# A change to a kernel

A Trainium2 kernel in raw Bass. Each change is traced through the code before it is run; then its result is given, and at the end why.

## The inputs

From the reference program:

~~~python
kernel_name = 'mk_adaln_d1_jaxref_r4_bd4b18'
~~~

The reference program's inputs, by name, type and shape:

~~~text
L0_attn_x: float32 [8, 1024, 256]
L0_attn_A: float32 [256, 256]
L0_attn_B: float32 [256, 256]
L0_attn_C: float32 [256, 256]
L0_attn_gamma: float32 [256]
L0_attn_beta: float32 [256]
L0_ffn_wf: float32 [256, 256]
L0_ffn_uf: float32 [256, 256]
L0_ffn_bf: float32 [256]
L0_ffn_wi: float32 [256, 256]
L0_ffn_ui: float32 [256, 256]
L0_ffn_bi: float32 [256]
L0_ffn_wc: float32 [256, 256]
L0_ffn_uc: float32 [256, 256]
L0_ffn_bc: float32 [256]
L0_ffn_wo: float32 [256, 256]
L0_ffn_uo: float32 [256, 256]
L0_ffn_bo: float32 [256]
L0_ffn_in_c: float32 [256]
L0_c: float32 [8, 256]
L0_wmod: float32 [256, 1536]
~~~

## The kernel

This version passes the check below. Parts that the changes do not touch are left out, as marked.

~~~python
import concourse.bass as bass
from concourse import mybir
from contextlib import ExitStack
class At:
    def __init__(self, i, c):
        self.i, self.c = i, c
    def lin(self, k, c0=0):
        c = k * self.c + c0
        return c if isinstance(self.i, int) else self.i * (2 * k) + c
    def half(self, k, back, c0=0):
        c = k * ((self.c - back) // 2) + c0
        return c if isinstance(self.i, int) else self.i * k + c
def adaln_kernel(nc, x, A, B, C, gamma, beta, wf, uf, bf, wi, ui, bi, wc, uc, bc, wo, uo, bo, in_c, cond, wmod, out):
# ... lines 14 to 19 left out
    P = 128
    NB, S, D = x.shape
    K = P // NB
    L = S // K
    H = D // P
    SKIP = 16
    PAIRS = L // 2
    SP0 = SKIP // 2
    RP1 = PAIRS - SP0
    W = 2 * D
    EPS = 1e-5
    TOL = 2.0 ** -18
    R1LAG = 5
    UNITS1 = PAIRS + 4
    EARLY = ["B", "A", "C"]
# ... lines 35 to 41 stand in the diff
    NT = L // TB
    HT = TB // 2
    POS = TB * K
    ML = 8
    XL = 10
    OL = XL + 9
    NU = NT * NB
    U0 = UNITS1 - RP1 - R1LAG
# ... lines 50 to 59 left out
    x_v = x.rearrange("b (k t) d -> (b k) (t d)", k=K)
    x_t = x.rearrange("b (k t) d -> b t k d", k=K)
    out_t = out.rearrange("b (k t) d -> b t k d", k=K)
# ... lines 63 to 67 left out
    with ctx:
        def sb(name, shape, dt=f32):
            return ctx.enter_context(nc.sbuf_tensor(name, shape, dt))
        def sem(name):
            return ctx.enter_context(nc.semaphore(name))
# ... lines 73 to 78 left out
        SPLIT = ["C", "wf", "wi", "wc", "uf", "ui", "uc", "wo"]
# ... lines 80 to 91 left out
        state = sb("state", [P, PAIRS * W])
        hsh = sb("hsh", [P, 2, H, NB, HT, K], f32r)
        hsl = sb("hsl", [P, 2, H, NB, HT, K], f32r)
        hs = sb("hs", [P, H, NB, 4, K])
# ... lines 96 to 111 left out
        pre = sb("pre", [P, D])
        h_skip = sb("h_skip", [P, D])
        h_end = sb("h_end", [P, D])
        stA = sb("stA", [P, 2, 2 * NB, 6])
        stB = sb("stB", [P, 2, 6])
        mvA = sb("mvA", [P, 2, 2])
# ... lines 118 to 122 left out
        ngA = sb("ngA", [P, 2])
# ... lines 124 to 133 left out
        mv, ve, rstd = mvA, veA, rstdA
        whi["B"], wlo["B"] = chi, clo
        ca1, sa = uvec[:, 0:D], uvec[:, D:W]
        hmT_hi, hmT_lo = (r[:, :, :, :].rearrange("p i m n -> p i (m n)") for r in (hi, lo))
        at = RAW * W
        raw = {n: state[:, at + i * W:at + (i + 1) * W].rearrange("p (m d) -> p m d", m=H) for i, n in enumerate(EARLY)}
        at += len(EARLY) * W
        for i, n in enumerate(LATE):
            raw[n] = wx[:, i, :].rearrange("p (m d) -> p m d", m=H)
        rows = wx[0:NB, len(LATE):len(LATE) + 2, :].rearrange("b i (j d) -> b (i j) d", j=2)
        shr = wx[0:NB, 0:2, :].rearrange("b i (j d) -> b (i j) d", j=2)[:, 0:3, :]
        bo_b = wx[0:NB, len(LATE) + 2, 0:D]
        wm = [state[:, at + 2 * j * W:at + 2 * (j + 1) * W].rearrange("p (k n) -> p k n", k=H) for j in range(3)]
        at += 6 * W
        gamma_b = state[0:NB, at:at + D]
        beta_b = state[0:NB, at + D:at + 2 * D]
        cn = state[0:NB, at + W:at + W + D]
        csig = state[0:NB, at + W + D:at + 2 * W]
        at += 2 * W
        scT = state[:, at:at + H * NB].rearrange("p (k b) -> p k b", k=H)
        scE = state[:, at + D:at + D + H * P].rearrange("p (k b n) -> p k b n", k=H, b=NB)
        at += W
        mods, signs, sizes = (state[0:NB, at + i * 4 * D:at + (i + 1) * 4 * D].rearrange("b (i d) -> b i d", i=4) for i in range(3))
        def bank(name):
            return ctx.enter_context(nc.psum_tensor(name, [P, 512], f32))
        psR, psC, psT, psF, psI, psG, psW, psO = (bank(n) for n in (
            "psR", "psC", "psT", "psF", "psI", "psG", "psW", "psO"))
        BANK = {"B": psI, "A": psG, "C": psI}
        LBANK = (psG, psI)
        q_ident = sem("q_ident")
        q_table = sem("q_table")
        q_w = {n: sem("q_w_" + n) for n in EARLY + LATE}
        q_wm = {n: sem("q_wm_" + n) for n in ("ca", "sa", "wm1", "wm2")}
        q_cond = sem("q_cond")
        q_bias = sem("q_bias")
# ... lines 169 to 181 left out
        q_colt = sem("q_colt")
# ... lines 183 to 203 left out
        a_T = sem("a_T")
        a_hT = sem("a_hT")
        a_hl = sem("a_hl")
        a_sc = sem("a_sc")
        a_B = sem("a_B")
        a_xb = sem("a_xb")
        a_r = sem("a_r")
        a_pre = sem("a_pre")
        a_tanh = sem("a_tanh")
        a_end = sem("a_end")
        s_x = [sem(f"s_xin{i}") for i in range(2)]
        s_tA = [sem(f"s_tA{i}") for i in range(2)]
        s_tW = [sem(f"s_tW{i}") for i in range(2)]
        s_tG = [sem(f"s_tG{i}") for i in range(2)]
        s_h = [sem(f"s_hin{i}") for i in range(3)]
        s_r = sem("s_r")
        s_pre = sem("s_pre")
        s_tanh = sem("s_tanh")
        s_hsh = sem("s_hsh")
        s_hsl = sem("s_hsl")
# ... lines 224 to 227 left out
        s_mvA = sem("s_mvA")
        s_veA = sem("s_veA")
        s_rA = sem("s_rA")
        s_ngA = sem("s_ngA")
        s_nA = sem("s_nA")
# ... lines 233 to 268 left out
        s_oz = sem("s_oz")
        s_fin = sem("s_fin")
        s_out = sem("s_out")
        k_diff = sem("k_diff")
        k_sum = sem("k_sum")
        k_flag = sem("k_flag")
        s_apart = sem("s_apart")
        of_start = [*q_w.values(), *q_wm.values(), q_cond, q_bias, q_wT, q_whi, q_wlo, q_lT, q_lhi, q_llo, q_sig,
                    q_silu, q_scTp, q_scT, q_mod, q_tab, q_col, q_colt, q_rowT, q_cb, q_rows, q_sbc, q_wob, q_wobr, q_wobd, q_gb, q_shr, q_shc, q_bias0,
                    *a_x, *a_xp, a_stats, a_mv, a_ve, a_rstd, a_tmp, a_h, *a_park, *a_park3, a_T, a_hT,
                    a_hl, a_sc, a_B, a_xb, a_r, a_pre, a_tanh, a_end]
        of_middle = [*s_x, *s_tA, *s_tW, *s_h, s_r, s_pre, s_tanh, s_hsh, s_hsl, s_skip, s_C, s_z, s_stA, s_mvA, s_veA, s_rA, s_ngA, s_nA,
                     s_zn, s_xg, s_zg, s_x1, s_stB, s_mvB, s_veB, s_rB, s_ngB, s_nB, s_xn, s_T, s_hi, s_lo, *s_gate,
                     s_f, s_i, s_g, s_fc, s_ig, s_c, s_chi, s_clo, k_diff, k_sum]
        of_end = [s_U, s_u, s_W, s_wx, s_ua, s_ot, s_ob, s_cl, s_Ul, s_uz, s_ub, s_oz, s_tL, s_fin, s_fp, *s_tG, k_flag, s_apart]
        r_over = sem("r_over")
# ... lines 285 to 291 stand in the diff
                if n < 2:
                    n = 0
                if n:
                    with eng.Fori(0, n) as i:
                        unit(At(i, a), a)
                        unit(At(i, a + 1), a + 1)
                for c in range(a + 2 * n, b):
                    unit(At(0, c), c)
        def pair1(v, ref, back):
            return v.lin(1, SP0 - back) if ref - back < RP1 else v.lin(1, -RP1 - back)
# ... lines 302 to 305 left out
        def row(p, off=0, n=W):
            return state[:, bass.ds(p * W + off, n)]
        def xb_of(t, m):
            return state[:, (t // 2) * W + m * D + (t % 2) * P:(t // 2) * W + m * D + (t % 2 + 1) * P]
        def pair_of(t, first):
            return t[:, :, :, first:first + 2, :].rearrange("p m b t k -> p m b (t k)")
        def by_chunk(t):
            return t.rearrange("p (b k) -> p b k", b=NB)
        def by_half(t):
            return t.rearrange("p (m b k) -> p m b k", m=H, b=NB)
        def tiles_of(n):
            b = n % NB
            return state[:, (n // NB) * HT * W:(n // NB + 1) * HT * W].rearrange("p (j b d) -> p j b d", j=2, b=NB)[:, :, b, :]
# ... lines 319 to 339 left out
        def rounds(eng, body, name):
            left = eng.alloc_register("rounds_" + name)
            eng.reg_mov(left, K)
            with eng.Fori(0, left) as r:
                body()
                eng.wait_ge(k_flag, 1)
                eng.reg_mov(left, eng.value_load(again[0:1, 0:1], min_val=0, max_val=K))
# ... lines 347 to 350 left out
        def _(sp):
            weights = dict(zip(("A", "B", "C", "wf", "wi", "wc", "uf", "ui", "uc", "wo", "uo"),
                               (A, B, C, wf, wi, wc, uf, ui, uc, wo, uo)))
            def load(what):
                if what == "cond":
                    sp.dma_start(cn, cond).then_inc(q_cond, 16)
                elif what == "ca":
                    sp.dma_start(wm[0][:, :, D:W], wmod_v[:, :, D:W]).then_inc(q_wm["ca"], 16)
                elif what == "sa":
                    sp.dma_start(wm[0][:, :, 0:D], wmod_v[:, :, 0:D]).then_inc(q_wm["sa"], 16)
                elif what in ("wm1", "wm2"):
                    j = int(what[2])
                    sp.dma_start(wm[j], wmod_v[:, :, j * W:(j + 1) * W]).then_inc(q_wm[what], 16)
                elif what[0] == "x":
                    i = int(what[1])
                    if i >= 6:
                        sp.wait_ge(a_tmp, 2 * (i - 5))
                    done = a_xp[i - 2] if 2 <= i < 6 else a_x[i % 2]
                    sp.dma_start(tile1(i), x_v[:, (SP0 + i) * W:(SP0 + i + 1) * W]).then_inc(done, 16)
                elif what == "bias":
                    for dst, src in ((bias[:, 0, :], bf), (bias[:, 1, :], bi), (bias[:, 2, :], bc), (c0[:, :], in_c)):
                        sp.dma_start(dst, src.rearrange("(m p) -> p m", p=P),
                                     allow_slow_non_contiguous=True).then_inc(q_bias, 16)
# ... lines 374 to 380 stand in the diff
            def unit1(v, ref):
                if has(ref, 8, PAIRS - 8):
                    sp.wait_ge(a_tmp, v.lin(2, -2))
                    p = pair1(v, ref, 0)
                    sp.dma_start(xin[:, ref % 2, :], x_v[:, bass.ds(p * W, W)]).then_inc(a_x[ref % 2], 16)
                if has(ref, 2, PAIRS):
                    sp.wait_ge(a_h, v.lin(2, -2))
# ... lines 388 to 390 left out
                for what in LOADS.get(ref, []):
# ... lines 392 to 432 left out
            def store(o):
                if o < LAST:
                    sp.wait_ge(s_fin, o + 1)
                elif o in ON_POOL:
# ... lines 437 to 442 left out
            def unit2(u):
# ... lines 444 to 451 left out
                for c, (_, _, _, at) in enumerate(CSEQ):
                    if c >= 5 and at == u + 2:
                        load_h(c)
                if has(u, ML + 1, NU - 2):
                    load_x(u - ML + 1)
                if u == XL:
                    sp.wait_ge(q_wobr, 1)
                    sp.dma_start(rows_d[:, 3, :], rows[:, 3, :]).then_inc(q_wobd, 16)
# ... lines 460 to 471 left out
            sp.reg_mov(left, K)
            with sp.Fori(0, left) as r:
                for what in FIRST:
                    load(what)
                walk(sp, RUNS1, unit1)
# ... lines 477 to 488 left out
                sp.reg_mov(left, sp.value_load(again[0:1, 0:1], min_val=0, max_val=K))
# ... lines 490 to 498 left out
        def _(pool):
            pool.memset(ident[:, :], 0.0).then_inc(q_ident, 1)
            pool.wait_ge(q_ident, 1)
            pool.affine_select(out=ident[:, :], in_=ident[:, :], compare_op=ALU.not_equal, fill=1.0, base=0,
                               pattern=[[-1, P]], channel_multiplier=1).then_inc(q_ident, 1)
            pool.memset(mhalf[:, :], -0.5).then_inc(q_ident, 1)
            pool.memset(ones[:, :], 1.0).then_inc(q_ident, 1)
            pool.memset(epst[:, :], EPS).then_inc(q_ident, 1)
            pool.memset(h_skip[:, :], 0.0).then_inc(q_ident, 1)
# ... lines 508 to 534 stand in the diff
                    pool.tensor_tensor(ve[:, :], mv[:, :, 1], epst[:, :], ALU.add).then_inc(a_ve, 1)
                    pool.wait_ge(a_ve, v.lin(1))
                    pool.tensor_tensor(rstd[:, :], ve[:, :], mhalf[:, :], ALU.pow).then_inc(a_rstd, 1)
                    if ref == 1:
                        pool.wait_ge(q_tab, 2)
                    for tt in range(2):
# ... lines 541 to 547 stand in the diff
            def low(p):
                pool.wait_ge(s_hsh, p + 1)
                j, t = p // 4 % 2, p % 4 * 2
                pool.tensor_tensor(pair_of(hsl[:, j], t), pair_of(hs, 2 * p % 4), pair_of(hsh[:, j], t).bitcast(f32),
                                   ALU.subtract).then_inc(s_hsl, 1)
            def xg_of(m):
                pool.wait_ge(s_x[m % 2], 32 * (m // 2 + 1))
                pool.wait_ge(s_tA[m % 2], 16 * (m // 2 + 1))
                xg = two(xin[:, m % 2, :])
                pool.tensor_tensor(xg, xg, both(tA[:, m % 2, D:W]), ALU.add).then_inc(s_xg, 1)
            def unit2(u):
                m, o = u - ML, u - OL
# ... lines 560 to 574 stand in the diff
                if has(o, 0, LAST):
                    pool.wait_ge(s_ot, o + 1)
# ... lines 577 to 582 stand in the diff
                if has(u, U0, PAIRS - U0) and u != ML:
                    if o >= 0:
                        pool.wait_ge(s_fin, o + 1)
                    elif norm:
                        pool.wait_ge(s_x1, m + 1)
                    low(u)
                if has(o + 1, 0, LAST):
                    if o >= 0:
# ... lines 591 to 594 left out
                    pool.tensor_tensor(t, t, uvec[:, :], ALU.add).then_inc(s_ua, 1)
                if norm:
                    pool.wait_ge(s_mvB, 2 * m + 2)
                    pool.tensor_tensor(veB[:, :], mvB[:, :, 1], epst[:, :], ALU.add).then_inc(s_veB, 1)
# ... lines 599 to 603 left out
                    pool.tensor_tensor(nmB[:, :], ngB[:, :], rstdB[:, :], ALU.mult).then_inc(s_nB, 1)
                if has(m, 1, NU - 2):
                    xg_of(m + 1)
            def last_outputs():
                pool.wait_ge(s_tL, 16 * 4)
                for i, o in enumerate(ON_POOL):
                    t = two(tanh_of(o))
                    pool.wait_ge(s_ot, LAST + TANHS.index(o) + 1)
                    pool.tensor_tensor(t, t, both(gb_of(o)), ALU.mult).then_inc(s_ob, 1)
                    pool.wait_ge(s_ob, LAST + i + 1)
                    pool.tensor_tensor(tiles_of(o), t, tiles_of(o), ALU.add).then_inc(s_fp, 1)
            def body():
                walk(pool, RUNS1, unit1)
# ... lines 617 to 621 left out
        def _(act):
# ... lines 623 to 625 left out
            def weight(name):
# ... lines 627 to 629 left out
                act.activation(dst[:, :, :], src, ACT.Copy).then_inc(q_whi, 1)
            def late(i):
                act.wait_ge(q_lT, i + 1)
                dst = whi[LATE[i]] if LATE[i] in whi else uoT
                act.activation(dst[:, :, :], LBANK[i % 2][:, :].rearrange("p (k d) -> p k d", k=H), ACT.Copy).then_inc(q_lhi, 1)
            def prepare():
                act.wait_ge(q_cond, 16)
                act.activation(csig, cn, ACT.Sigmoid).then_inc(q_sig, 1)
            def tanhs(v, tt):
# ... lines 639 to 644 stand in the diff
                if rec:
                    tanhs(v, 0)
                if ahead:
                    step(2 * p)
                if ref in LATE1:
                    late(LATE1[ref][0])
                if has(ref, 3, PAIRS):
                    act.wait_ge(a_T, v.lin(1, -2))
                    if ref >= 5:
                        act.wait_ge(a_B, v.lin(1, -4))
                    b = (ref - 3) % 2
# ... lines 656 to 661 stand in the diff
                if ref == 4:
                    act.wait_ge(q_mod, 4)
                    act.activation(mods[:, 2:4, :], psR[0:NB, :].rearrange("b (i d) -> b i d", i=2), ACT.Copy).then_inc(q_col, 1)
                if has(ref, 4, PAIRS):
                    act.wait_ge(a_B, v.lin(1, -3))
                    act.activation(row(pair1(v, ref, 4)), (psW, psO)[ref % 2][:, :], ACT.Copy).then_inc(a_xb, 1)
                if has(ref, 1, PAIRS):
                    act.wait_ge(a_rstd, v.lin(1))
                    for tt in range(2):
                        act.wait_ge(a_tmp, v.lin(2, tt - 1))
                        h = htok(ref - 1)[:, tt * D:(tt + 1) * D]
                        act.activation(h, h, ACT.Copy, scale=rstd[:, tt:tt + 1]).then_inc(a_sc, 1)
                if ref == 3:
                    act.wait_ge(q_mod, 3)
                    act.activation(mods[:, 0:2, :], psF[0:NB, :].rearrange("b (i d) -> b i d", i=2), ACT.Copy).then_inc(q_col, 1)
                if ref in (1, 3, 4):
                    weight({1: "B", 3: "A", 4: "C"}[ref])
# ... lines 679 to 684 stand in the diff
                    for m in range(H):
                        act.wait_ge(s_pre, 2 * t + m + 1)
                        act.activation(hs[:, m, :, t % 4, :], by_chunk(pre[:, m * P:(m + 1) * P]), ACT.Tanh).then_inc(s_tanh, 1)
                else:
                    act.wait_ge(s_pre, 2 * t + 2)
                    act.activation(hs[:, :, :, t % 4, :], by_half(pre[:, :]), ACT.Tanh).then_inc(s_tanh, H)
            def high(p):
# ... lines 692 to 694 left out
                j, t = p // 4 % 2, p % 4 * 2
                act.activation(pair_of(hsh[:, j], t), pair_of(hs, 2 * p % 4), ACT.Copy).then_inc(s_hsh, 1)
            def normal(dst, m, nm, rstd, done):
                for j in range(2):
                    act.activation(dst[:, j * D:(j + 1) * D], tiles_of(m)[:, j, :], ACT.Identity, bias=nm[:, j:j + 1],
                                   scale=rstd[:, j:j + 1]).then_inc(done, 1)
            def xn_of(m):
# ... lines 702 to 707 stand in the diff
                act.activation(ngB[:, :], mvB[:, :, 0], ACT.Copy, scale=-1.0).then_inc(s_ngB, 1)
            def hi_of(n):
                act.wait_ge(s_T, n + 1)
                if n == 0:
                    act.wait_ge(q_cb, 2)
                if n >= 2:
                    act.wait_ge(s_W, n - 1)
                for k in range(H):
                    act.activation(hi[:, n % 2, k, :], psT[:, k * POS:(k + 1) * POS], ACT.Copy,
                                   scale=cb1T[:, k, n % NB:n % NB + 1]).then_inc(s_hi, 1)
            def unit2(u):
                rec = has(u, U0, PAIRS - U0)
# ... lines 720 to 730 stand in the diff
                    act.wait_ge(s_c, n)
                    act.activation(chi[:, :, :], cst[:, :, :], ACT.Copy).then_inc(s_chi, 1)
                if has(o, 0, LAST):
                    act.wait_ge(s_ua, o + 1)
                    act.activation(wx[:, o % NWX, :], wx[:, o % NWX, :], ACT.Tanh).then_inc(s_ot, 1)
                if u == ML + 1:
# ... lines 737 to 745 stand in the diff
                if rec and u != ML + 1:
                    step(2 * u + 1)
                if u == ML:
                    for i, src in enumerate((psW[0:NB, :], psI[0:NB, 0:D])):
                        act.wait_ge(q_gb, 3 + i)
                        act.activation(shr[:, 2 * i:2 * i + 2 - i, :], src.rearrange("b (i d) -> b i d", d=D), ACT.Copy).then_inc(q_shr, 1)
                if has(n + 1, 1, NU - 1):
                    hi_of(n + 1)
                if rec and u != ML:
                    high(u)
                if has(n, NB, LAST) and n % NB == 0:
# ... lines 757 to 759 left out
                    act.activation(uvec[:, :], psO[:, :], ACT.Copy).then_inc(s_u, 1)
                if has(n, 0, NU):
# ... lines 762 to 765 left out
                    for i, (dst, src, fn, s) in enumerate(((psF[:, :], psF, ACT.Sigmoid, s_f), (psI[:, :], psI, ACT.Sigmoid, s_i),
                                                           (gg[:, :, :].rearrange("p m n -> p (m n)"), psG, ACT.Tanh, s_g))):
# ... lines 768 to 773 left out
            def last_outputs():
                act.wait_ge(s_ua, LAST)
                for j, src in enumerate((psF, psG)):
                    act.wait_ge(s_Ul, j + 1)
                    act.activation(uvec[:, j * D:(j + 1) * D], src[:, 0:D], ACT.Copy).then_inc(s_u, 1)
                for i, o in enumerate(TANHS):
# ... lines 780 to 785 left out
                    act.activation(tanh_of(o), src, ACT.Tanh).then_inc(s_ot, 1)
            def body():
                prepare()
                walk(act, RUNS1, unit1)
# ... lines 790 to 794 left out
        def _(dve):
# ... lines 796 to 798 left out
            def prepare():
                dve.wait_ge(q_sig, 1)
                dve.tensor_tensor(csig, cn, csig, ALU.mult).then_inc(q_silu, 1)
                dve.wait_ge(q_scTp, 1)
                dve.tensor_copy(scE, psR[:, 0:H * NB].rearrange("p (k b o) -> p k b o", k=H, o=1)
                                .broadcast_to([P, H, NB, K])).then_inc(q_scT, 1)
# ... lines 805 to 809 left out
                dve.tensor_scalar(ca1, psC[:, D:W], 1.0, None, ALU.add).then_inc(q_tab, 1)
# ... lines 811 to 815 left out
            def split_tables():
                dve.wait_ge(q_bias, 16 * 7)
# ... lines 818 to 832 left out
            def adds1(v, tt):
                p = v.lin(1, SP0 - R1LAG)
                for m in range(H):
                    dve.wait_ge(a_r, v.lin(4, -4 * R1LAG + 2 * tt + m + 1))
                    dve.tensor_tensor(pre[:, m * P:(m + 1) * P], (psR, psF)[m][:, 0:P], row(p, m * 2 * P + tt * P, P),
                                      ALU.add).then_inc(a_pre, 1)
            def unit1(v, ref):
                rec, norm, ahead = has(ref, R1LAG, RP1), has(ref, 1, PAIRS), ref >= RP1 + R1LAG
                p = ref - RP1 - R1LAG
# ... lines 842 to 852 left out
                if rec:
                    dve.wait_ge(a_xb, v.lin(1, 1 - R1LAG))
                    adds1(v, 0)
                if ahead:
                    if p == 0:
                        boundary()
                    dve.wait_ge(a_xb, RP1 + p + 1)
                    step(2 * p)
                if ref - 1 in LATE1:
                    late(LATE1[ref - 1][1])
                if norm:
# ... lines 864 to 877 left out
                    elif pair >= THREE:
                        dve.wait_ge(a_park[(ref - 1) % 2], v.half(16, 1, -8 * THREE))
                    for tt in range(2):
                        dve.wait_ge(a_mv, v.lin(2, tt - 1))
                        dve.scalar_tensor_tensor(halfw(dst, tt), halfw(src, tt), mv[:, tt, 0:1], ca1,
                                                 ALU.subtract, ALU.mult).then_inc(a_tmp, 1)
# ... lines 884 to 886 left out
                if rec:
                    adds1(v, 1)
                if ahead:
                    step(2 * p + 1)
                if ref in LATE1:
                    late(LATE1[ref][0])
                if has(ref, 3, PAIRS):
                    dve.wait_ge(a_hT, v.lin(1, -2))
                    b = (ref - 3) % 2
                    dve.tensor_tensor(hmT_lo[:, b, :], (psT, psC)[b][:, :], hmT_hi[:, b, :].bitcast(f32),
                                      ALU.subtract).then_inc(a_hl, 1)
# ... lines 898 to 900 left out
                    weight_low(0, "B")
                if ref == 5:
                    weight_low(1, "C")
                if ref == 9:
                    dve.wait_ge(q_rowT, 1)
                    dve.tensor_scalar(cb1T[:, :, :], psG[:, 0:H * NB].rearrange("p (m b) -> p m b", m=H), 1.0, None, ALU.add).then_inc(q_cb, 1)
                    dve.tensor_copy(sbT[:, :, :], psG[:, H * NB:2 * H * NB].rearrange("p (m b) -> p m b", m=H)).then_inc(q_cb, 1)
# ... lines 908 to 916 stand in the diff
                    for m in range(H):
                        dve.wait_ge(s_r, 2 * t + m + 1)
                        dve.tensor_tensor(pre[:, m * P:(m + 1) * P], (psR, psF)[m][:, 0:P], xb[:, m, :], ALU.add).then_inc(s_pre, 1)
                else:
                    dve.wait_ge(s_r, 2 * t + 2)
                    dve.tensor_tensor(pre[:, :].rearrange("p (m n) -> p m n", m=H),
                                      psR[:, 0:D].rearrange("p (m n) -> p m n", m=H), xb, ALU.add).then_inc(s_pre, H)
            def projected_tiles(c):
# ... lines 925 to 927 left out
                z = state[:, T * HT * W + (j * NB + b) * D:T * HT * W + (j * NB + b + 2) * D]
                dve.tensor_tensor(z, (psC, psO)[c % 2][:, :], hin[:, c % 3, :], ALU.add).then_inc(s_z, 1)
# ... lines 930 to 933 left out
            def mean_var(m):
                dve.wait_ge(s_stA, 2 * max(projected(m // NB, j, m % NB // 2 * 2) for j in range(2)))
                dve.wait_ge(s_nA, m)
                apart(dve)
                for j in range(2):
                    dve.bn_aggr(mvA[:, j, :], stA[:, m // NB % 2, 2 * (m % NB) + j, :]).then_inc(s_mvA, 1)
# ... lines 940 to 949 left out
            def scaled_rows(m):
                dve.wait_ge(s_zg, m + 1)
                dve.tensor_tensor(tiles_of(m), two(zn[:, :]), two(xin[:, m % 2, :]), ALU.add).then_inc(s_x1, 1)
            def unit2(u):
                rec = has(u, U0, PAIRS - U0)
                m, n, o = u - ML, u - XL, u - OL
                here = [c for c in range(len(CSEQ)) if CSEQ[c][3] == u]
# ... lines 957 to 963 stand in the diff
                if n == NU:
                    last_state()
                elif has(n - 1, 0, NU):
                    dve.wait_ge(s_i, 2 * n)
                    dve.wait_ge(s_g, 2 * n)
                    i2 = psI[:, :].rearrange("p (m n) -> p m n", m=H)
                    dve.tensor_tensor(i2, i2, gg[:, :, :], ALU.mult).then_inc(s_ig, 1)
# ... lines 971 to 976 left out
                    dve.tensor_tensor(cst[:, :, :], i2, gf[:, :, :], ALU.add).then_inc(s_c, 1)
                if has(m, 1, NU - 1) and m % NB:
                    mean_var(m)
                if u == ML:
                    projected_tiles(here[1])
                elif here:
# ... lines 983 to 987 left out
                    dve.tensor_tensor(clo[:, :, :], cst[:, :, :], chi[:, :, :].bitcast(f32), ALU.subtract).then_inc(s_clo, 1)
                if rec:
                    step(2 * u + 1)
                if u == SP0 - 1:
                    dve.wait_ge(s_tanh, 4 * SP0)
                    dve.tensor_copy(by_half(h_skip[:, :]), hs[:, :, :, (SKIP - 1) % 4, :]).then_inc(s_skip, 1)
                    projected_tiles(here[1])
# ... lines 995 to 1000 stand in the diff
                    dve.tensor_tensor(rows[:, 3, :], psG[0:NB, 0:D], bo_b, ALU.add).then_inc(q_wobr, 1)
                if has(n + 1, 0, NU):
                    dve.wait_ge(s_hi, 2 * n + 4)
                    for k in range(H):
                        dve.scalar_tensor_tensor(lo[:, (n + 1) % 2, k, :], psT[:, k * POS:(k + 1) * POS],
                                                 cb1T[:, k, (n + 1) % NB:(n + 1) % NB + 1],
                                                 hi[:, (n + 1) % 2, k, :].bitcast(f32), ALU.mult, ALU.subtract).then_inc(s_lo, 1)
                if u == XL - 1:
                    dve.wait_ge(q_shc, 1)
                    dve.tensor_tensor(biasT[:, :, :, :], psI[:, D:D + 3 * H * NB].rearrange("p (n m b) -> p n m b", n=3, m=H),
                                      bias[:, :, :].rearrange("p n (m o) -> p n m o", o=1).broadcast_to([P, 3, H, NB]),
                                      ALU.add).then_inc(q_bias0, 1)
                if has(m, 1, NU - 1):
                    scaled_rows(m)
                if has(o, 0, LAST):
                    dve.wait_ge(s_ob, o + 1)
                    dve.tensor_tensor(tiles_of(o), two(wx[:, o % NWX, :]), tiles_of(o), ALU.add).then_inc(s_fin, 1)
                if has(m, 1, NU - 1):
                    row_stats(m)
                if has(n, 0, NU):
# ... lines 1021 to 1024 left out
                    dve.tensor_tensor(gf[:, :, :], psF[:, :].rearrange("p (m n) -> p m n", m=H), prev, ALU.mult).then_inc(s_fc, 1)
                    dve.wait_ge(s_W, n + 1)
                    dve.wait_ge(s_tW[n % 2], 16 * (n // 2 + 1))
                    dve.tensor_tensor(two(sum_of(n)), two(sum_of(n) if n >= HELD else psW[:, :]), both(tW[:, n % 2, :]), ALU.add).then_inc(s_wx, 1)
                if u == PAIRS + 8:
                    dve.wait_ge(s_hsl, PAIRS)
                    dve.tensor_tensor(by_half(pre[:, :]), hs[:, :, :, (L - 1) % 4, :], by_half(h_end[:, :]), ALU.subtract).then_inc(k_diff, 1)
                    dve.wait_ge(k_diff, 1)
                    near = hs[:, 0, 0:4, :, :].rearrange("p b t k -> p (b t k)")
                    dve.tensor_scalar(near, pre[:, :], -TOL, None, ALU.is_ge).then_inc(k_diff, 1)
                    dve.wait_ge(k_diff, 2)
                    dve.scalar_tensor_tensor(pre[:, :], pre[:, :], TOL, near, ALU.is_le, ALU.mult).then_inc(k_diff, 1)
                    dve.wait_ge(k_diff, 3)
                    dve.reduce_sum(cnt[:, :], pre[:, :], AX.X).then_inc(k_diff, 1)
                if u == PAIRS + 9:
                    dve.wait_ge(k_sum, 1)
                    dve.tensor_scalar(miss[:, :], psT[0:1, 0:1], P * D - 0.5, float(K), ALU.is_lt, ALU.mult).then_inc(k_diff, 1)
                    dve.wait_ge(k_diff, 5)
                    dve.tensor_copy(again[:, :], miss[:, :]).then_inc(k_flag, 1)
            def last_state():
                for m in range(H):
# ... lines 1046 to 1048 left out
                    dve.tensor_tensor(i2, i2, gg[:, m, :], ALU.mult).then_inc(s_ig, 1)
# ... lines 1050 to 1052 left out
                    dve.tensor_tensor(cst[:, m, :], i2, gf[:, m, :], ALU.add).then_inc(s_cl, 1)
            def last_outputs():
                for j in range(2):
                    dve.wait_ge(s_u, NT + j)
                    half = slice(j * D, (j + 1) * D)
                    for o in TANHS[0:4]:
                        last = dve.tensor_tensor(tanh_of(o)[:, half], uvec[:, half], sum_of(o)[:, half], ALU.add)
                        if j:
                            last.then_inc(s_uz, 1)
                dve.wait_ge(s_tL, 16 * 4)
                for i, o in enumerate(o for o in range(LAST, NU) if o not in ON_POOL):
                    t = two(tanh_of(o))
                    dve.wait_ge(s_ot, LAST + TANHS.index(o) + 1)
                    dve.tensor_tensor(t, t, both(gb_of(o)), ALU.mult).then_inc(s_oz, 1)
                    dve.wait_ge(s_oz, i + 1)
                    dve.tensor_tensor(tiles_of(o), t, tiles_of(o), ALU.add).then_inc(s_fin, 1)
# ... lines 1069 to 1074 stand in the diff
                    unit2(u)
                last_outputs()
            rounds(dve, body, "dve")
        @block.tensor
        def _(pe):
            pe.wait_ge(q_ident, 7)
            def table(what, ps, first):
                pe.wait_ge(q_wm[what], 16)
# ... lines 1083 to 1092 left out
            def batch_columns():
                pe.wait_ge(q_col, 2)
                pe.wait_ge(q_whi, 2)
                for i in range(2):
                    for m in range(H):
                        at = (i * H + m) * NB
                        last = pe.transpose(psG[:, at:at + NB], mods[:, 2 - i, m * P:(m + 1) * P], ident[0:NB, 0:NB])
# ... lines 1100 to 1112 left out
            def late(i):
                if i == 0:
                    pe.wait_ge(q_cb, 2)
                elif i == 1:
# ... lines 1117 to 1131 left out
            def recur1(v, tt, first):
                for k in range(H):
                    if not first:
                        pe.wait_ge(a_tanh, v.lin(4, -4 * R1LAG + 2 * tt - 1 + k))
                    for m in range(H):
                        if k == 0 and m == 1 and not first:
                            pe.wait_ge(a_pre, v.lin(4, -4 * R1LAG + 2 * tt))
                        ins = pe.matmul((psR, psF)[m][:, 0:P], AT[:, k, m * P:(m + 1) * P], hs[:, k, :, 1 - tt, :],
                                        start=(k == 0), stop=(k == H - 1), skip_group_check=True)
                        if k == H - 1:
                            ins.then_inc(a_r, 1)
            def unit1(v, ref):
                rec, ahead = has(ref, R1LAG, RP1), ref >= RP1 + R1LAG
                p = ref - RP1 - R1LAG
                if ahead:
                    step(2 * p)
                if ref in LATE1:
                    late(LATE1[ref][0])
# ... lines 1150 to 1156 stand in the diff
                    if not has(ref, back, PAIRS):
                        return
                    if first == 0:
                        if ref == back:
                            pe.wait_ge(q_whi, 1)
                            pe.wait_ge(q_wlo, 1)
                        elif ref > back + 1:
                            pe.wait_ge(a_xb, v.lin(1, -1 - back))
                        pe.wait_ge(a_hT, v.lin(1, 1 - back))
                        pe.wait_ge(a_hl, v.lin(1, 1 - back))
# ... lines 1167 to 1173 left out
                    if end == 3 * H * H:
                        last.then_inc(a_B, 1)
                times_b(4, 0, 8)
                if rec:
                    recur1(v, 1, False)
                if ahead:
                    step(2 * p + 1)
                times_b(4, 8, 3 * H * H)
                if has(ref, 2, PAIRS):
                    if ref >= 4:
                        pe.wait_ge(a_hT, v.lin(1, -3))
                        pe.wait_ge(a_hl, v.lin(1, -3))
# ... lines 1186 to 1196 left out
                if ref == 4:
                    weight("C")
                if ref == 8:
                    batch_columns()
                if ref in LATE1:
                    late(LATE1[ref][1])
            def step(t):
# ... lines 1204 to 1210 stand in the diff
                        if separate and k == 0 and m == 1 and t > 0:
                            pe.wait_ge(s_pre, 2 * t)
                        ps = (psR, psF)[m][:, 0:P] if separate else psR[:, m * P:(m + 1) * P]
                        ins = pe.matmul(ps, AT[:, k, m * P:(m + 1) * P], hs[:, k, :, (t - 1) % 4, :],
                                        start=(k == 0 and (separate or m == 0)),
                                        stop=(k == H - 1 and (separate or m == H - 1)), skip_group_check=True)
                        if k == H - 1 and separate:
                            ins.then_inc(s_r, 1)
                if not separate:
                    ins.then_inc(s_r, H)
# ... lines 1221 to 1241 left out
            def split3(ps, name, xhi, xlo, start, stop, at=0, columns=POS):
                n = 0
                for m in range(H):
                    for k in range(H):
                        for w, xx in ((whi, xhi), (whi, xlo), (wlo, xhi)):
                            n += 1
                            last = pe.matmul(ps[:, at + m * columns:at + (m + 1) * columns],
# ... lines 1249 to 1281 left out
            def times_wo(n):
# ... lines 1283 to 1290 left out
                for j in range(2):
                    c = 0
                    for k in range(H):
                        for h, w in ((hi, whi), (hi, wlo), (lo, whi)):
                            c += 1
                            last = pe.matmul(ps[:, j * D:(j + 1) * D], h[:, n % 2, k, j * P:(j + 1) * P], w["wo"][:, k, :],
# ... lines 1297 to 1306 left out
            def shift_wo():
# ... lines 1308 to 1310 left out
                pe.wait_ge(a_xb, PAIRS)
                n = 0
                for k in range(H):
                    for s, w in ((sbT_hi, whi), (sbT_hi, wlo), (sbT_lo, whi)):
                        n += 1
                        last = pe.matmul(psG[0:NB, 0:D], s[:, k, :], w["wo"][:, k, :], start=(n == 1), stop=(n == 3 * H))
# ... lines 1317 to 1326 left out
            def shift_columns():
                pe.wait_ge(q_shr, 2)
                for i in range(3):
                    for m in range(H):
                        at = D + (i * H + m) * NB
                        last = pe.transpose(psI[:, at:at + NB], shr[:, i, m * P:(m + 1) * P], ident[0:NB, 0:NB])
                last.then_inc(q_shc, 1)
            def unit2(u):
                n = u - XL
                x, rec = has(n, 0, NU), has(u, U0, PAIRS - U0)
                here = [c for c in range(len(CSEQ)) if CSEQ[c][3] == u]
                if u == ML:
                    project(here[0])
                if rec:
                    step(2 * u)
                if u == ML:
                    project(here[1])
                    shift_row(1)
                elif here:
# ... lines 1346 to 1349 left out
                if rec:
                    step(2 * u + 1)
                if u == ML - 1:
# ... lines 1353 to 1355 left out
                if u == ML:
# ... lines 1357 to 1389 left out
            def body():
                prepare()
                walk(pe, RUNS1, unit1)
# ... lines 1393 to 1415 left out
~~~

## The check

Each version is built for the chip and then run in the instruction-level simulator with its race detector on. The run must end, and the outputs must be finite and agree with the reference within bounds. A version can fail by a data race, a semaphore race, a deadlock, NaN or inf, wrong values, a read of memory that it has not written, or a refusal by the build. The simulator fills memory that was never written with NaN and refuses most reads of bytes that still belong to an earlier tile.

## Change 1, to the kernel above

~~~diff
--- before.py
+++ after.py
@@ -35,7 +35,8 @@
     LATE = ["wf", "wi", "wc", "uf", "ui", "uc", "wo", "uo"]
     FIRST = ["cond", "ca", "x0", "sa", "B", "x1", "x2", "wm1", "A", "x3", "wm2", "x4", "C", "x5"]
     LOADS = {3: ["bias"], 4: ["x6"], 5: ["x7", "wf"], 6: ["wi"], 7: ["wc"], 8: ["uf"], 9: ["ui"], 10: ["uc"],
-             11: ["wo"], 12: ["uo"], 13: ["tabs"]}
+             11: ["wo"], 12: ["uo"], 26: ["tabs"]}
+    PEELED = 18
     RAW = 12
     THREE = 8
     TB = 16
@@ -285,7 +286,7 @@
         r_next = sem("r_next")
         def ranges(cuts, end):
             return list(zip(cuts, cuts[1:] + [end]))
-        RUNS1 = ranges([*range(max(LOADS) + 2), *range(RP1, UNITS1)], UNITS1)
+        RUNS1 = ranges([*range(PEELED), *range(RP1, UNITS1)], UNITS1)
         def walk(eng, runs, unit):
             for a, b in runs:
                 n = (b - a) // 2
@@ -374,7 +375,7 @@
                     for dst, src in ((gamma_b, gamma), (beta_b, beta), (bo_b, bo)):
                         sp.dma_start(dst, src.rearrange("(o n) -> o n", o=1).broadcast_to([NB, D])).then_inc(q_bias, 16)
                 elif what == "tabs":
-                    sp.wait_ge(q_colt, 8)
+                    sp.wait_ge(q_colt, 12)
                     sp.dma_start(rows_d[:, 0:3, :], rows[:, 0:3, :]).then_inc(q_rows, 16)
                 else:
                     sp.dma_start(raw[what], weights[what].rearrange("(m p) d -> p m d", p=P)).then_inc(q_w[what], 16)
@@ -508,27 +509,26 @@
             pool.memset(c0z[:, :, :], 0.0).then_inc(q_ident, 1)
             pool.wait_ge(q_ident, 7)
             def tables(i):
-                given = mods[:, 0:4:3, :]
+                g = i % 2
+                given, sign, size = mods[:, 3 * g, :], signs[:, g, :], sizes[:, g, :]
                 if i == 0:
                     pool.wait_ge(q_col, 2)
-                    pool.tensor_scalar(signs[:, 0:2, :], given, 0.0, 2.0, ALU.is_ge, ALU.mult).then_inc(q_colt, 1)
-                elif i == 1:
-                    pool.wait_ge(q_colt, 1)
-                    pool.tensor_scalar(signs[:, 0:2, :], signs[:, 0:2, :], -1.0, None, ALU.add).then_inc(q_colt, 1)
-                elif i == 2:
-                    pool.wait_ge(q_colt, 2)
-                    pool.tensor_tensor(sizes[:, 0:2, :], signs[:, 0:2, :], given, ALU.mult).then_inc(q_colt, 1)
-                elif i == 3:
-                    pool.wait_ge(q_colt, 3)
-                    pool.tensor_scalar(sizes[:, 0:2, :], sizes[:, 0:2, :], 0.25, None, ALU.max).then_inc(q_colt, 1)
-                elif i == 4:
-                    pool.wait_ge(q_colt, 4)
-                    pool.tensor_tensor(sizes[:, 0, :], sizes[:, 0, :], signs[:, 0, :], ALU.mult).then_inc(q_colt, 1)
-                    pool.tensor_tensor(rows[:, 2, :], sizes[:, 1, :], signs[:, 1, :], ALU.mult).then_inc(q_colt, 1)
+                elif i == 10:
+                    pool.wait_ge(q_bias, 16 * 7)
+                if i >= 2:
+                    pool.wait_ge(q_colt, i - 1)
+                if i < 2:
+                    pool.tensor_scalar(sign, given, 0.0, 2.0, ALU.is_ge, ALU.mult).then_inc(q_colt, 1)
+                elif i < 4:
+                    pool.tensor_scalar(sign, sign, -1.0, None, ALU.add).then_inc(q_colt, 1)
+                elif i < 6:
+                    pool.tensor_tensor(size, sign, given, ALU.mult).then_inc(q_colt, 1)
+                elif i < 8:
+                    pool.tensor_scalar(size, size, 0.25, None, ALU.max).then_inc(q_colt, 1)
+                elif i < 10:
+                    pool.tensor_tensor((size, rows[:, 2, :])[g], size, sign, ALU.mult).then_inc(q_colt, 1)
                 else:
-                    pool.wait_ge(q_bias, 16 * 7)
-                    pool.wait_ge(q_colt, 6)
-                    pool.tensor_tensor(rows[:, i - 5, :], sizes[:, 0, :], (gamma_b, beta_b)[i - 5], ALU.mult).then_inc(q_colt, 1)
+                    pool.tensor_tensor(rows[:, g, :], sizes[:, 0, :], (gamma_b, beta_b)[g], ALU.mult).then_inc(q_colt, 1)
             def unit1(v, ref):
                 if has(ref, 1, PAIRS):
                     pool.wait_ge(a_mv, v.lin(2))
@@ -541,7 +541,7 @@
                         pool.wait_ge(a_sc, v.lin(2, tt - 1))
                         h = htok(ref - 1)[:, tt * D:(tt + 1) * D]
                         pool.tensor_tensor(h, h, sa, ALU.add).then_inc(a_h, 1)
-                if 6 <= ref < 13:
+                if 6 <= ref < 18:
                     tables(ref - 6)
                 if ref >= RP1 + R1LAG:
                     low(ref - RP1 - R1LAG)
@@ -560,15 +560,14 @@
                 norm = has(m, 0, NU)
                 if u == ML:
                     xg_of(0)
-                if u == ML + 1:
-                    low(ML)
-                    xg_of(1)
                 if norm:
                     pool.wait_ge(s_mvA, 2 * m + 2)
                     pool.tensor_tensor(veA[:, :], mvA[:, :, 1], epst[:, :], ALU.add).then_inc(s_veA, 1)
                     pool.wait_ge(s_veA, m + 1)
                     pool.wait_ge(s_zn, 2 * m)
                     pool.tensor_tensor(rstdA[:, :], veA[:, :], mhalf[:, :], ALU.pow).then_inc(s_rA, 1)
+                    if u == ML + 1:
+                        low(ML)
                     pool.wait_ge(s_rA, m + 1)
                     pool.wait_ge(s_ngA, m + 1)
                     pool.tensor_tensor(nmA[:, :], ngA[:, :], rstdA[:, :], ALU.mult).then_inc(s_nA, 1)
@@ -577,6 +576,8 @@
                     pool.wait_ge(s_tG[o % 2], 16 * (o // 2 + 1))
                     t = two(wx[:, o % NWX, :])
                     pool.tensor_tensor(t, t, both(gb_of(o)), ALU.mult).then_inc(s_ob, 1)
+                if u == ML + 1:
+                    xg_of(1)
                 if norm:
                     pool.wait_ge(s_zn, 2 * m + 2)
                     pool.tensor_tensor(two(zn[:, :]), two(zn[:, :]), both(tA[:, m % 2, 0:D]), ALU.mult).then_inc(s_zg, 1)
@@ -639,6 +640,9 @@
                 for m in range(H):
                     act.wait_ge(a_pre, v.lin(4, -4 * R1LAG + 2 * tt + m + 1))
                     act.activation(hs[:, m, :, tt, :], by_chunk(pre[:, m * P:(m + 1) * P]), ACT.Tanh).then_inc(a_tanh, 1)
+            def starts():
+                for m in range(H):
+                    act.activation(hs[:, m, :, 3, 1:K], by_chunk(pre[:, m * P:(m + 1) * P])[:, :, 0:K - 1], ACT.Tanh).then_inc(a_end, 1)
             def unit1(v, ref):
                 rec, ahead = has(ref, R1LAG, RP1), ref >= RP1 + R1LAG
                 p = ref - RP1 - R1LAG
@@ -656,6 +660,8 @@
                     act.activation(hmT_hi[:, b, :], (psT, psC)[b][:, :], ACT.Copy).then_inc(a_hT, 1)
                 if rec:
                     tanhs(v, 1)
+                if ref == RP1 + R1LAG - 1:
+                    starts()
                 if ahead:
                     step(2 * p + 1)
                     high(p)
@@ -679,6 +685,8 @@
                 if ref in LATE1:
                     late(LATE1[ref][1])
             def step(t):
+                if t == 1:
+                    act.wait_ge(a_end, 5)
                 if t >= 4:
                     act.wait_ge(s_hsl, (t - 4) // 2 + 1)
                 if t < 2 * XL:
@@ -702,6 +710,10 @@
                 act.wait_ge(s_nB, m + 1)
                 act.wait_ge(s_T, m)
                 normal(xn2, m, nmB, rstdB, s_xn)
+            def ngA_of(m):
+                act.wait_ge(s_mvA, 2 * m + 2)
+                act.wait_ge(s_nA, m)
+                act.activation(ngA[:, :], mvA[:, :, 0], ACT.Copy, scale=-1.0).then_inc(s_ngA, 1)
             def ng_of(m):
                 act.wait_ge(s_mvB, 2 * m + 2)
                 act.wait_ge(s_nB, m)
@@ -720,11 +732,12 @@
                 m, n, o = u - ML, u - XL, u - OL
                 if u == ML + 1:
                     ng_of(0)
-                    xn_of(0)
                 if rec:
                     step(2 * u)
                 if u == ML + 1:
+                    xn_of(0)
                     high(ML)
+                    ngA_of(1)
                 if has(m - 1, 1, NU - 1):
                     xn_of(m - 1)
                 if has(n - 1, 0, NU) and (n - 1) % NB < NB - 1:
@@ -737,9 +750,8 @@
                     step(2 * u + 1)
                     hi_of(0)
                 if has(m, 0, NU):
-                    act.wait_ge(s_mvA, 2 * m + 2)
-                    act.wait_ge(s_nA, m)
-                    act.activation(ngA[:, :], mvA[:, :, 0], ACT.Copy, scale=-1.0).then_inc(s_ngA, 1)
+                    if m != 1:
+                        ngA_of(m)
                     act.wait_ge(s_nA, m + 1)
                     act.wait_ge(s_x1, m)
                     normal(zn, m, nmA, rstdA, s_zn)
@@ -908,9 +920,6 @@
             def boundary():
                 dve.wait_ge(a_tanh, 4 * RP1)
                 dve.tensor_copy(by_half(h_end[:, :]), hs[:, :, :, 1, :]).then_inc(a_end, 1)
-                dve.wait_ge(a_end, 2)
-                dve.tensor_copy(hs[:, :, :, 3, 1:K], by_half(h_end[:, :])[:, :, :, 0:K - 1]).then_inc(a_end, 1)
-                dve.memset(hs[:, :, :, 3, 0:1], 0.0).then_inc(a_end, 1)
             def step(t):
                 xb = state[:, (t // 2) * W:(t // 2 + 1) * W].rearrange("p (m t n) -> p m t n", m=H, t=2)[:, :, t % 2, :]
                 if t < 2 * XL:
@@ -957,7 +966,7 @@
                 if u == ML:
                     projected_tiles(here[0])
                     mean_var(0)
-                if rec:
+                if rec and u != ML + 1:
                     step(2 * u)
                 if u == ML - 1:
                     split_tables()
@@ -995,6 +1004,7 @@
                 if u == ML:
                     scaled_rows(0)
                     row_stats(0)
+                    step(2 * u + 2)
                     projected_tiles(here[2])
                 if u == ML + 1:
                     dve.wait_ge(q_gb, 1)
@@ -1069,6 +1079,7 @@
             def body():
                 prepare()
                 dve.tensor_copy(hs[:, :, :, 1, :], by_half(h_skip[:, :])).then_inc(a_end, 1)
+                dve.memset(hs[:, :, :, 3, 0:1], 0.0).then_inc(a_end, 1)
                 walk(dve, RUNS1, unit1)
                 dve.wait_ge(a_xb, PAIRS)
                 for u in range(U0, UNITS2):
@@ -1150,7 +1161,7 @@
                 if rec:
                     if ref == R1LAG:
                         pe.wait_ge(q_col, 2)
-                        pe.wait_ge(a_end, 1)
+                        pe.wait_ge(a_end, 2)
                         pe.wait_ge(q_whi, 2)
                     recur1(v, 0, ref == R1LAG)
                 def times_b(back, first, end):
@@ -1204,7 +1215,7 @@
                 separate = t < 2 * XL
                 for k in range(H):
                     if t == 0:
-                        pe.wait_ge(a_end, 4)
+                        pe.wait_ge(a_end, 3 + k)
                     else:
                         pe.wait_ge(s_tanh, 2 * t - 1 + k)
                     for m in range(H):
~~~

### Trace

1. Hunks in order.
- LOADS: "tabs" moves from unit 13 to 26. `PEELED = 18` is new.
- RUNS1: the cuts become `range(PEELED)` and `range(RP1, UNITS1)`.
- SP "tabs": `q_colt` threshold 8 to 12.
- Pool `tables`: seven calls become twelve, on mods, signs, sizes and rows. The guard becomes `6 <= ref < 18`.
- Pool unit2: `low(ML)` and `xg_of(1)` move later (hsl, xin, s_xg).
- ACT: new `starts()` writes `hs[:, m, :, 3, 1:K]` from `pre` with a_end. `step(1)` waits `a_end >= 5`. `ngA_of(1)` moves earlier, and `xn_of(0)` moves after `step(2 * u)`.
- DVE: boundary loses its slot-3 copy and memset. The memset goes to body. `step(2 * ML + 2)` moves into unit ML.
- PE: a_end thresholds become 2, and 3 + k.

2. Sizes. A PSUM bank of 512 columns is copied into a row of W, so W = 512, D = 256, H = 2. `psT[:, k * POS:...]` fills one bank, so POS = 256, K = 16, NB = 8. The table area of `state` starts at 12W, then 3W for raw (15W), 6W for wm (21W), 2W for gamma/beta/cn/csig (23W), W for scT/scE (24W), and 6W for mods, signs and sizes (30W). PAIRS is therefore at least 30. L is a multiple of 16, so PAIRS is at least 32 and RP1 at least 24, with SP0 = 8. PAIRS = 32 is used below; it gives UNITS1 = 36 and U0 = 7.

3. Which units are peeled? `ranges` zips cuts with the next cut. The old cuts 0..14 then 24 gave (14,24), so units 0..13 were peeled. The new cuts 0..17 then 24 give (17,24), with n = 3. `Fori(0, 3)` runs `unit(At(i, 17), 17)` and `unit(At(i, 18), 18)`, and then unit 23 follows. Peeled units are 0..16 only; ref 17 is a loop body covering units 17, 19 and 21.

4. Does table work fall in that body? The guard `6 <= ref < 18` admits ref 17, so `tables(11)` is emitted inside the loop and runs three times. Its wait is `q_colt >= 10`, and increments take q_colt to 12, 13, 14. SP at unit 26 waits for 12 after `a_h >= 50`, so count and rewrite do not block it. Re-running would be harmless only if its inputs stay.

5. Who writes the inputs? `tables(11)` reads `beta_b = state[0:NB, 21W + D : 21W + 2D]` and `sizes` at 28W. ACT in unit v writes `row(pair1(v, ref, 4))`, with `v.lin(1, SP0 - back)` = v + 4. In unit 17 that is row 21, all partitions and all W columns, which covers gamma_b and beta_b.

6. Could Pool in unit 17 read beta before that write? ACT's unit1 issues the row copy (a_xb) before the two `a_sc` activations. Pool's h adds wait `a_sc >= 34` in unit 17, and `tables(11)` comes after them. The ACT queue is strict FIFO by the Trainium skill's PSUM page, and the copy precedes the a_sc pair. So beta_b holds xb values already on the first trip, and also in units 19 and 21. `rows[:, 1, :]` becomes size times xb data. It goes to rows_d at unit 26, so the shift table is wrong.

7. Gamma: `tables(10)` runs in Pool unit 16, after that unit's h adds, and reads gamma_b at 21W. ACT's row 21 write is in unit 17. Is the read ordered before it? ACT's printed waits before the copy are a_pre, `a_T >= 15`, `a_B >= 13` and 14. PE's a_B rests on a_hT and a_hl of 14. DVE's a_pre needs a_mv of unit 17, whose mv reuse needs at most Pool's a_ve of unit 16, which precedes `tables(10)`. ACT's `a_rstd >= 17` would order it but comes after the copy. `q_colt` is waited only by Pool and by SP at unit 26. No printed line orders Pool's gamma read before ACT's write. DVE lines 842 to 852 and 884 to 886 are left out.

8. The same gap touches the bias DMAs: Pool's `q_bias >= 112` wait used to be in unit 11 and thus upstream of later units through a_h. Now it is in unit 16 after that unit's h adds, so no printed chain carries it to ACT's unit 17 copy. DMA writes of gamma_b and beta_b against ACT's write of row 21 are likewise unordered in the printed lines.

9. Other table steps. Units 6 and 7 compute signs 0 and 1; `q_colt >= i - 1` in units 8 to 15 covers the producer two calls back. For i = 9, `size` g = 1 and `sign` were completed at calls 7 and 3. Call 10 waits 9, which includes call 8's size. mods at 24W..26W are last read by call 5 (unit 11), before row 24 is written in unit 20. sizes at 28W is overwritten from unit 24, after the loop. These close.

10. a_end. The body copy gives 1 and the memset 2, both DVE. `starts()` gives two from ACT, and boundary's h_end copy gives one from DVE. Boundary waits only `a_tanh >= 4 * RP1`, met by the last tanh before `starts()`. PE's step(0) waits 3 for k = 0. That 3 can come from boundary's copy before `starts()` has written m = 0. Then PE reads `hs[:, 0, :, 3, :]` unordered with ACT. For k = 1, 4 can be boundary plus only m = 0. The wait can be met by different increments. This is a second fault, at unit 29.

11. `pre` for starts: tanhs(v,1) waited for both halves. DVE's next write of `pre` is step(0), which waits s_r from PE, and that waits a_end; it has the same weak threshold. The h_end copy against ACT step(1), writing slot 1: the wait for 5 needs all five and closes.

12. Second-half moves. DVE unit ML now runs step(18) after row_stats(0). It needs PE's step(18) in unit ML + 1, which needs s_tanh 35 and 36 from step(17), issued by ACT in unit ML. `projected_tiles(here[2])` now stands behind step(18). Whether PE's path there reaches round depends on lines 1346 to 1389, mostly left out. Pool's `low(ML)` before the s_rA wait needs `high(8)`, which ACT issues before `ngA_of(1)`; that agrees. `ngA_of(1)` waits mean_var(1) on DVE, before any need of it. No cycle is visible.

13. Weighing. The misplaced peel makes beta's table wrong on every schedule. Before any output is compared, row 21 is written by ACT in unit 17 with nothing printed ordering it behind Pool's unit 16 gamma read or the bias DMAs, which the race detector should report first. The a_end race comes later, at unit 29. The forecast is a data race on `state` row 21, with wrong values as the runner-up and the a_end semaphore race third.

Verdict before the run: it fails with a data race (chance of passing: 3 in 100).

### Result

The version failed with a data race.

~~~text
RaceCondition: Single-core race (core 0)
WRITE(state) without proper synchronization with prior op READ(state) which is Pool instruction #88, but this WRITE is only synchronized with Pool instructions through #85.
Prior Instruction I-1002 :  PL TensorTensor wait:S[q_colt]>=9 out=[dt.float32@wx_set+4096:[[5632, 8], [1, 256]]] in=[dt.float32@state_set+14336:[[16384, 8], [1, 256]], dt.float32@state_set+10752:[[16384, 8], [1, 256]]] op=AluOpType.mult  update:S[q_colt]++1
Current Instruction I-2388 : ACT Activation out=[dt.float32@state_set:R[Activation_tmp_2386][[16384, 128], [1, 512]]] in=[dt.float32@psO_set:[[512, 128], [1, 512]], 0, 1, 0] func=ActivationFunctionType.Copy  update:S[a_xb]++1
~~~

## Trying a fix

Step 7 found it: I-1002 is Pool's gamma product at unit 16 (`q_colt` 9, #88); I-2388 is ACT's row 21 copy, ordered only through #85. Both products must precede unit 16's `a_rstd`, so units 14 and 15 take two calls each. Step 10's `a_end` race needs boundary's wait.

~~~diff
--- before.py
+++ after.py
@@ -542,6 +542,9 @@
                         h = htok(ref - 1)[:, tt * D:(tt + 1) * D]
                         pool.tensor_tensor(h, h, sa, ALU.add).then_inc(a_h, 1)
-                if 6 <= ref < 18:
+                if 6 <= ref < 14:
                     tables(ref - 6)
+                elif 14 <= ref < 16:
+                    tables(2 * ref - 20)
+                    tables(2 * ref - 19)
                 if ref >= RP1 + R1LAG:
                     low(ref - RP1 - R1LAG)
@@ -920,4 +923,5 @@
             def boundary():
                 dve.wait_ge(a_tanh, 4 * RP1)
+                dve.wait_ge(a_end, 4)
                 dve.tensor_copy(by_half(h_end[:, :]), hs[:, :, :, 1, :]).then_inc(a_end, 1)
             def step(t):
~~~

ACT waits `a_rstd >= 16` in unit 16, before its row 21 copy, so calls 10 and 11 in unit 15 are ordered. Twelve calls still raise `q_colt` to 12, all in peeled units. The `a_end` wait puts boundary's increment after both of `starts()`, which need nothing from boundary, so it adds no cycle. The risk left is the moved second-half steps, whose partners partly stand in left-out lines. Chance of passing: 80 in 100.

The patched version passed the check.

The pass confirms that the moved products and the new `a_end` wait hold together; the `a_end` line was not tested alone, and nothing was run on a chip. The patch cures the fault. It gives up one call per unit in units 14 and 15, and boundary's overlap with `starts()`. "Both products must precede" overstates: with both products in unit 16, an ACT wait for `q_colt >= 12` before the row 21 copy would also do. With beta's product left in unit 17, that wait would deadlock, since Pool's h adds before the product wait for the `a_sc` that ACT gives after the copy. "Step 10's `a_end` race needs boundary's wait" likewise: a separate semaphore for `starts()` would do.

## Why change 1 failed

The rule comes from the code and the message: an engine that overwrites bytes which another engine reads must be ordered behind that read, by its own wait or through other engines, before it issues the overwrite. Before the change, gamma and beta were read in units 11 and 12, so later `a_rstd` waits on ACT's in-order queue covered them.

For `a_end` the rule is that an increment which a wait does not count is safe when it comes after the wait, or after the increments that the wait counted. Boundary's increment was neither. With its wait for 4 it is always the fifth, behind those that PE counts.

A chip would be harmed. Engines are unsynchronized, and beta is wrong on every schedule: in unit 17 Pool waits for `a_sc`, which ACT's FIFO queue gives after overwriting row 21.

The trace in hindsight. The forecast was right. Step 7 decided it, and its pair is the pair in the message. False: step 13, "The misplaced peel makes beta's table wrong". Row reuse already spoils beta on the first trip through unit 17, so peeling that unit would not have saved it. The patched version keeps `PEELED = 18`, with the loop still starting at 17, and passes with no table call left in unit 16 or later. Step 10's `a_end` fault is real in the printed counts but was not run separately. The pass bears out step 12: no deadlock in the simulator. Steps 7 and 12 leaned on left-out DVE and PE lines.

To carry over. When a read of a buffer overlaid on reused rows is moved to a later unit, compute which unit overwrites that row and find a wait, issued before the overwrite, that reaches past the read. When a second engine starts incrementing a counted semaphore, check that each threshold identifies the intended producer.
